# A change to a kernel

A Trainium2 kernel in raw Bass. Each change is traced through the code before it is run; then its result is given, and at the end why.

## The inputs

From the reference program:

~~~python
kernel_name = 'mk_perceiver_d1_seqx_r4_7f30c4'
~~~

The reference program's inputs, by name, type and shape:

~~~text
x: float32 [16, 64, 256]
ctx_1024: float32 [16, 1024, 256]
L0_xattn_cos: float32 [1024, 32]
L0_xattn_sin: float32 [1024, 32]
L0_xattn_ln_lat_g: float32 [256]
L0_xattn_ln_lat_b: float32 [256]
L0_xattn_ln_ctx_g: float32 [256]
L0_xattn_ln_ctx_b: float32 [256]
L0_xattn_Wq: float32 [256, 1024]
L0_xattn_Wkv: float32 [256, 2048]
L0_xattn_Wo: float32 [1024, 256]
L0_xattn_bo: float32 [256]
L0_attn_Wqkv: float32 [768, 256]
L0_attn_bqkv: float32 [768]
L0_attn_Wout: float32 [256, 256]
L0_attn_bout: float32 [256]
L0_attn_proj: float32 [16, 16, 64]
L0_ffn_Wg: float32 [256, 8]
L0_ffn_W1: float32 [8, 256, 1024]
L0_ffn_b1: float32 [8, 1024]
L0_ffn_W2: float32 [8, 1024, 256]
L0_ffn_b2: float32 [8, 256]
~~~

## The kernel

This version passes the check below. Parts that the changes do not touch are left out, as marked.

~~~python
from contextlib import ExitStack
import numpy as np
import concourse.bass as bass
from concourse import mybir
F32 = mybir.dt.float32
F32R = mybir.dt.float32r
U32 = mybir.dt.uint32
I32 = mybir.dt.int32
ALU = mybir.AluOpType
ACT = mybir.ActivationFunctionType
P = 128
B, N, D = 16, 64, 256
S = 1024
H, DH = 16, 64
HALF = DH // 2
INNER = H * DH
KC = D // P
PAIRS = H // 2
ST = S // P
TOK = B * N
TT = TOK // P
STEPS = B * PAIRS
QUADS = STEPS // 4
HT = ST // 2
HALF_S = S // 2
TILES = B * ST
# ... lines 27 to 32 left out
E = 8
# ... lines 34 to 40 left out
AH, AD, AM = 16, 16, 64
# ... lines 42 to 44 left out
def build(nc, x, ctx_1024, cos, sin, lat_g, lat_b, ctx_g, ctx_b, Wq, Wkv, Wo, bo, Wqkv, bqkv, Wout, bout, proj,
          Wg, W1, b1, W2, b2, out):
    with ExitStack() as ctx:
        def sem(name):
            return ctx.enter_context(nc.semaphore(name))
        def sb(name, shape, dt=F32, scope=ctx):
            return scope.enter_context(nc.sbuf_tensor(name, shape, dt))
        ident = sb("ident", [P, P])
        consts = sb("consts", [P, 8])
        vecs = sb("vecs", [P, 4, KC])
        bcol = sb("bcol", [P, KC, HALF])
        l_parts = sb("l_parts", [P, 4])
        g_last = sb("g_last", [P, 1])
        bst = sb("bst", [P, 2, 6])
        mv = sb("mv", [P, 2, 2])
        ve = sb("ve", [P, 2])
        rstd = sb("rstd", [P, 2])
# ... lines 62 to 78 stand in the diff
        before = sb("before", [P, TT + 1, E])
        numbers = sb("numbers", [P, 1])
        wg = sb("wg", [P, KC, E])
        cvec = sb("cvec", [P, 2])
        xattn = ctx.enter_context(ExitStack())
# ... lines 84 to 86 left out
        ctab = sb("ctab", [P, S], F32, xattn)
        stab = sb("stab", [P, S], F32, xattn)
        ct = sb("ct", [P, 3, 2, KC, HALF_S], F32R, xattn)
        xc = sb("xc", [P, 3, 2, HT, D], F32R, xattn)
        with ExitStack() as first:
# ... lines 92 to 97 left out
            xl_st6 = sb("xl_st6", [P, TT, 6], F32, first)
            xl_mom = sb("xl_mom", [P, TT, 2], F32, first)
            xl_vpe = sb("xl_vpe", [P, TT], F32, first)
# ... lines 101 to 110 left out
        kw = sb("kw", [P, 2, S], F32, xattn)
        kr = sb("kr", [P, 2, S], F32, xattn)
# ... lines 113 to 175 left out
        wo = sb("wo", [P, PAIRS, D], F32, lin)
# ... lines 177 to 185 left out
        w2_hi, w2_lo, h_lo = (w2_hi_0, w2_hi_1), (w2_lo_0, w2_lo_1), (h_lo_0, h_lo_1)
        xs = sb("xs", [P, XB, D + 2], F32, lin)
        gb2 = sb("gb2", [P, 2, D], F32, lin)
# ... lines 189 to 194 stand in the diff
        psK, psS = flat[:, 0:1024], flat[:, 1024:2048]
        psZ, psT, psO = (bank[:, 4], bank[:, 6]), bank[:, 5], (bank[:, 5, D:D + 4 * N], bank[:, 7, 0:4 * N])
        heads = bank[:, 2:4].rearrange("p h (t n) -> p h t n", n=N)
# ... lines 198 to 203 left out
        vec2_ld, wout_ld, misc_ld, b2_ld, proj_ld = (sem(n) for n in ("vec2_ld", "wout_ld", "misc_ld", "b2_ld", "proj_ld"))
# ... lines 205 to 213 left out
        vbd_ones = sem("vbd_ones")
# ... lines 215 to 229 left out
        xl_nmr_done, xl_norm_act = sem("xl_nmr_done"), sem("xl_norm_act")
        latT_ps, latT_done, latT_dve = sem("latT_ps"), sem("latT_done"), sem("latT_dve")
# ... lines 232 to 239 stand in the diff
        s_ps, exp_done, clamp_done, p_hi_done, p_lo_done = sem("s_ps"), sem("exp_done"), sem("clamp_done"), sem("p_hi_done"), sem("p_lo_done")
        z_ps, zt_done, o_ps, o_half, o_sum, o_done = (
            sem(n) for n in ("z_ps", "zt_done", "o_ps", "o_half", "o_sum", "o_done"))
        part_hi_done, part_lo_done, h_split = sem("part_hi_done"), sem("part_lo_done"), sem("h_split")
        y_ps, y_done, bo_ld, x2_ld, xbo_done = (sem(n) for n in ("y_ps", "y_done", "bo_ld", "x2_ld", "xbo_done"))
        def wait(eng, s, count):
            if count > 0:
                eng.wait_ge(s, count)
        def there(j):
            return 0 <= j < STEPS
        def due(j, first):
            return j >= first and (j - first) % 4 == 0 and (j - first) // 4 < QUADS
        def expert_of(eng, g):
# ... lines 253 to 258 stand in the diff
            return [j % PAIRS // 4 * 4 + j % 2 * 2 + a for a in range(2)]
        def last_key(h):
            return h // 2 * PAIRS + 5 + h % 2 * 2
        def step_part(whole, j):
            return whole[:, j // 2 % 2, j % 2].rearrange("p t c -> p (t c)")
        def quad_cols(n):
            return n // 2 * N, n % 2 * 4
        def hT(g, f):
            return raw[:, 1, g % 2 * 4 + f // 2, f % 2 * ROWS:(f % 2 + 1) * ROWS]
# ... lines 268 to 289 left out
        def _(sp):
            def context(b, i):
                tiles = slice(2 * i, 2 * i + 2)
                sp.dma_start(raw[:, b % 2, tiles], ctx_1024[b].rearrange("(p t) d -> p t d", t=ST)[:, tiles]).then_inc(ctx_ld[i], 16)
            sp.dma_start(cs_raw[:, 0], cos.rearrange("(p t) i -> p t i", t=ST)).then_inc(cs_ld, 16)
            sp.dma_start(cs_raw[:, 1], sin.rearrange("(p t) i -> p t i", t=ST)).then_inc(cs_ld, 16)
            for i in range(2):
                half = slice(i * TT // 2, (i + 1) * TT // 2)
# ... lines 298 to 302 left out
            for i in range(ST // 2):
                context(0, i)
            sp.dma_start(wk_raw[:], kv[:, :, 0:INNER]).then_inc(wk_ld, 16)
            sp.dma_start(wv[:], kv[:, :, INNER:2 * INNER]).then_inc(wv_ld, 16)
            sp.dma_start(w_last[:], Wkv[D - 1, INNER:2 * INNER].partition_broadcast(P)).then_inc(w_last_ld, 16)
            sp.dma_start(g_last[:], ctx_g[D - 1:D].partition_broadcast(P)).then_inc(w_last_ld, 16)
            sp.wait_ge(latT_ps, TT)
            for i in range(ST // 2):
# ... lines 311 to 330 stand in the diff
                    wait(sp, o_done, n)
                    sp.dma_start(l_parts[:], zt[P - 1:P, KC - 1].rearrange("o (p e) -> o p e", e=4)).then_inc(lsum_ld, 16)
                if due(j, 7):
                    n = (j - 7) // 4
                    sp.wait_ge(o_sum, 2 * n + 2)
                    sp.dma_start(l_rows.rearrange("q h (p e) -> (q h p) e", e=4), l_parts[:]).then_inc(lsum_ld, 16)
                if due(j, 8):
                    n = (j - 8) // 4
                    sp.wait_ge(lsum_ld, 64 * n + 32)
                    for h in range(2):
                        sp.dma_start(lsum[h * DH:(h + 1) * DH, :].rearrange("p (q c) -> p q c", q=2), l_rows[:, h].partition_broadcast(DH)).then_inc(lsum_ld, 16)
# ... lines 342 to 351 stand in the diff
            for i in range(2):
                sp.dma_start(wv[P - 1:P, KC - 1, i * 512:(i + 1) * 512], bias_rows[HALF * i:HALF * i + 1, :]).then_inc(bias_ld, 16)
            for j in range(STEPS + 5):
                step(j)
                if ST <= j < ST + AH:
                    h = j - ST
                    r = h % 8 * AD
                    if h == 0:
                        sp.wait_ge(feat_w_zero, 1)
                    sp.dma_start(feat_w[r:r + AD, h // 8, h % 2 * AM:(h % 2 + 1) * AM], proj[h]).then_inc(proj_ld, 16)
                if j in (STEPS - 14, STEPS - 12):
# ... lines 363 to 380 stand in the diff
                    sp.dma_start(wo[:, half], Wo.rearrange("(g p) n -> p g n", p=P)[:, half]).then_inc(wo_ld, 16)
            sp.wait_ge(ku_done, 2 * STEPS)
            sp.dma_start(v_bias[:], bqkv[2 * D:3 * D].partition_broadcast(P)).then_inc(misc_ld, 16)
# ... lines 384 to 386 left out
            def accumulate_from(t):
                sp.wait_ge(x2_done, t + 1)
                sp.dma_start(acc[t * P:(t + 1) * P, :], raw[:, 0, t]).then_inc(acc_st, 16)
# ... lines 390 to 396 left out
            sp.dma_start(b2_all[:], b2.partition_broadcast(P)).then_inc(b2_ld, 16)
# ... lines 398 to 402 left out
            def rows_in(g):
                at = sp.value_load(group_at[0:1, g:g + 1], min_val=0, max_val=E * TOK)
# ... lines 405 to 436 left out
        def _(pool):
# ... lines 438 to 443 left out
            pool.iota(fill[:, D:D + 1], [[1, 1]], base=TOK, channel_multiplier=1, allow_small_or_imprecise_dtypes=True).then_inc(fill_done, 1)
            pool.wait_ge(consts_done, 1)
# ... lines 446 to 457 stand in the diff
                pool.wait_ge(xl_stats, (c + 1) * TT // 2)
                pool.tensor_tensor(xl_vpe[:, t], xl_mom[:, t, 1], eps, ALU.add).then_inc(xl_var, 1)
                pool.wait_ge(xl_var, 3 * c + 1)
                pool.tensor_tensor(xl_sum[:, t], xl_vpe[:, t], eps, ALU.mult).then_inc(xl_var, 1)
                pool.wait_ge(xl_var, 3 * c + 2)
                pool.tensor_tensor(xl_vpe[:, t], xl_sum[:, t], xl_mom[:, t, 1], ALU.add).then_inc(xl_var, 1)
                pool.wait_ge(xl_var, 3 * c + 3)
                pool.tensor_tensor(xl_rsd[:, t], xl_vpe[:, t], consts[:, 2:3].to_broadcast([P, TT // 2]), ALU.pow).then_inc(xl_rstd, 1)
                pool.wait_ge(xl_rstd, c + 1)
                pool.tensor_tensor(xl_sum[:, t], xl_mom[:, t, 0], xl_rsd[:, t], ALU.mult).then_inc(xl_nmr_done, 1)
                pool.wait_ge(xl_nmr_done, 2 * c + 1)
                pool.tensor_scalar(xl_nmr[:, t], xl_sum[:, t], -1.0, None, ALU.mult).then_inc(xl_nmr_done, 1)
            def step(j):
                if there(j + 1):
                    i = (j + 1) % 2
                    pool.wait_ge(ku_done, 2 * (j + 2))
                    if j >= 0:
# ... lines 475 to 485 stand in the diff
                    pool.wait_ge(x_hi_done, j + 5)
                    pool.tensor_tensor(xc[:, n, 1, t, 0:D - 1], raw[:, (j + 4) // ST % 2, (j + 4) % ST, 0:D - 1], xc[:, n, 0, t, 0:D - 1].bitcast(F32),
                                       ALU.subtract).then_inc(x_lo_done, 1)
            def constants():
# ... lines 490 to 494 left out
                pool.wait_ge(mask_done, 1)
                pool.affine_select(out=square[:], in_=square[:], compare_op=ALU.is_ge, fill=0.0, base=0,
# ... lines 497 to 510 stand in the diff
                pool.wait_ge(l_var[c], t + 1)
                pool.tensor_tensor(rsd[:, c, t:t + 1], vpe[:, c, t:t + 1], cvec[:, 0:1], ALU.pow).then_inc(l_rstd[c], 1)
            def output_bias(t):
                if t == 0:
                    pool.wait_ge(bo_ld, 32)
                pool.wait_ge(xn_done[0], t + 1)
                pool.tensor_tensor(raw[:, 0, t], raw[:, 0, t], bout_all[:], ALU.add).then_inc(x1b_done, 1)
# ... lines 518 to 553 left out
        def _(act):
            for f, tab in enumerate((ctab, stab)):
                act.wait_ge(tab_ps, f + 1)
                act.copy(tab[:], (psK, psS)[f]).then_inc(tab_done, 1)
            act.wait_ge(tab_ps, 3)
            act.copy(vecs[:].rearrange("p v k -> p (v k)"), psZ[0][:, 0:4 * KC]).then_inc(vec_done, 1)
            def lat_turned(t):
                act.wait_ge(latT_ps, t + 1)
                for k in range(1 if t < TT // 2 else KC):
                    last = act.activation(latT[:, k, t * P:(t + 1) * P], lat_bank(t, k), ACT.Identity,
                                          bias=vecs[:, 1, k:k + 1], scale=vecs[:, 0, k:k + 1])
                last.then_inc(latT_done, 1)
            def key_weights(k):
                act.wait_ge(wk_ld, 16)
                act.copy(wk_hi[:, k], wk_raw[:, k]).then_inc(wk_hi_done, 1)
            def biases():
                act.wait_ge(bias_ps, 1)
                act.copy(bias_rows[:], bank[0:DH, 4, :]).then_inc(bias_done, 1)
            def step(j):
                if there(j):
# ... lines 574 to 584 stand in the diff
                    if due(j, 5 + c):
                        n = (j - 5 - c) // 4
                        act.wait_ge(z_ps, 4 * n + 3 + c)
                        wait(act, o_ps, n)
                        if n == 0:
                            act.wait_ge(wv_done, 2)
                        if c == KC - 1:
                            wait(act, lsum_ld, 64 * n)
                        act.copy(zt[:, c], psZ[c]).then_inc(zt_done, 1)
                if due(j, 7):
                    n = (j - 7) // 4
                    act.wait_ge(o_ps, n + 1)
                    wait(act, o_done, n)
                    act.copy(o_part[:], psO[1]).then_inc(o_half, 1)
                if there(j):
                    act.wait_ge(clamp_done, j + 1)
                    wait(act, z_ps, j // 2 * 2 - 2)
                    act.copy(step_part(p_hi, j), pr[:]).then_inc(p_hi_done, 1)
                if there(j + 4):
                    n, t = tile_at(j + 4)
                    act.wait_ge(xhat_done, j + 5)
                    if t == 0 and j + 4 >= 3 * HT:
# ... lines 607 to 623 stand in the diff
                act.wait_ge(q_ps, PAIRS * c + g + 1)
                act.copy(qo[:, g, c * 512:(c + 1) * 512], q_bank(g, c)).then_inc(q_act, 1)
            def latents_high(u):
                act.wait_ge(latT_done, TT // 2 + u + 1)
                act.copy(lat_part(0, u), latT[:, :, (TT // 2 + u) * P:(TT // 2 + u + 1) * P]).then_inc(part_hi_done, 1)
            def latents_normalised(t):
                act.wait_ge(xl_nmr_done, 2 * (t // (TT // 2)) + 2)
                act.activation(xl[:, t], xl[:, t], ACT.Identity, bias=xl_nmr[:, t:t + 1], scale=xl_rsd[:, t:t + 1]).then_inc(xl_norm_act, 1)
# ... lines 632 to 636 left out
            act.copy(bcol[:], vecs[:, 3].unsqueeze(2).to_broadcast([P, KC, HALF])).then_inc(vec_done, 1)
# ... lines 638 to 640 left out
            for n in range(PAIRS // 2):
                act.copy(wq_high(n), wq_raw[:, :, n * 2 * P:(n + 1) * 2 * P]).then_inc(part_hi_done, 1)
# ... lines 643 to 772 left out
        def _(dve):
# ... lines 774 to 784 left out
            for t in range(TT):
                if t % (TT // 2) == 0:
                    dve.wait_ge(x_ld[t // (TT // 2)], 16)
                dve.bn_stats(xl_st6[:, t], xl[:, t]).then_inc(xl_bn, 1)
                dve.wait_ge(xl_bn, t + 1)
                dve.bn_aggr(xl_mom[:, t], xl_st6[:, t]).then_inc(xl_stats, 1)
            dve.wait_ge(xl_rstd, 1)
            for t in range(2):
                dve.tensor_scalar(xl[:, t], xl[:, t], xl_mom[:, t, 0:1], xl_rsd[:, t:t + 1], ALU.subtract, ALU.mult).then_inc(xl_norm, 1)
            dve.wait_ge(vec_done, 1)
            for u in range(TT // 2):
                dve.wait_ge(latT_ps, u + 1)
                dve.tensor_scalar(latT[:, 1, u * P:(u + 1) * P], lat_bank(u, 1), vecs[:, 0, 1:2], vecs[:, 1, 1:2], ALU.mult, ALU.add).then_inc(latT_dve, 1)
            def key_weights(k):
                dve.wait_ge(wk_ld, 16)
                dve.wait_ge(wk_hi_done, k + 1)
                dve.tensor_tensor(wk_lo[:, k], wk_raw[:, k], wk_hi[:, k].bitcast(F32), ALU.subtract).then_inc(wk_lo_done, 1)
            def value_weights(k):
                rows = slice(0, P if k == 0 else P - 1)
                dve.scalar_tensor_tensor(out=wv[rows, k], in0=wv[rows, k], scalar=vecs[rows, 2, k:k + 1], in1=w_last[rows, :],
                                         op0=ALU.mult, op1=ALU.subtract).then_inc(wv_done, 1)
# ... lines 806 to 833 stand in the diff
                    dve.tensor_scalar(pr[:], pr[:], LOW, HIGH, ALU.max, ALU.min).then_inc(clamp_done, 1)
            def outputs(j):
                if due(j, 7):
                    n = (j - 7) // 4
                    dve.wait_ge(o_half, n + 1)
                    dve.tensor_tensor(o_part[:], psO[0], o_part[:], ALU.add).then_inc(o_sum, 1)
                    dve.wait_ge(lsum_ld, 64 * n + 16)
                    dve.reciprocal(l_parts[:], l_parts[:]).then_inc(o_sum, 1)
            def divided(j):
                if due(j, 9):
                    n = (j - 9) // 4
                    at, g = quad_cols(n)
                    dve.wait_ge(o_sum, 2 * n + 1)
                    dve.wait_ge(lsum_ld, 64 * n + 64)
                    dve.tensor_tensor(qo[:, g:g + 4, at:at + N], o_part[:].rearrange("p (g n) -> p g n", n=N),
                                      lsum[:].rearrange("p (g n) -> p g n", n=N), ALU.mult).then_inc(o_done, 1)
            def weights_low(j):
                if there(j):
                    dve.wait_ge(p_hi_done, j + 1)
                    wait(dve, z_ps, j // 2 * 2 - 2)
                    dve.tensor_tensor(step_part(p_lo, j), pr[:], step_part(p_hi, j).bitcast(F32), ALU.subtract).then_inc(p_lo_done, 1)
            def keys_turned(j, a):
                if there(j + 2):
                    i, f = j % 2, (j + 2) % 4 // 2
                    cols, places = slice(a * 512, (a + 1) * 512), slice(f * HALF_S, (f + 1) * HALF_S)
# ... lines 859 to 872 stand in the diff
                counted(j)
                moments_taken(j)
                clamped(j)
                keys_turned(j, 0)
# ... lines 877 to 882 stand in the diff
                if t % 2 == 0:
# ... lines 884 to 891 stand in the diff
                dve.tensor_tensor(wq_low(n), wq_raw[:, :, n * 2 * P:(n + 1) * 2 * P], wq_high(n).bitcast(F32), ALU.subtract).then_inc(part_lo_done, 1)
            def latents_low(u):
                dve.wait_ge(part_hi_done, PAIRS // 2 + u + 1)
                dve.tensor_tensor(lat_part(1, u), latT[:, :, (TT // 2 + u) * P:(TT // 2 + u + 1) * P], lat_part(0, u).bitcast(F32),
                                  ALU.subtract).then_inc(part_lo_done, 1)
# ... lines 897 to 926 left out
            def values(t):
# ... lines 928 to 931 left out
                for b in range(2):
                    rows, at = slice(b * N, (b + 1) * N), b * (AD + 1)
# ... lines 934 to 995 left out
            def constants():
# ... lines 997 to 1006 left out
                dve.tensor_scalar(group_full[:], iota[:, 0:TOK // ROWS], float(ROWS), float(ROWS), ALU.mult, ALU.add)
                for k in range(TOPK):
                    dve.scalar_tensor_tensor(out=xn_all[:, k, :, D], in0=iota[:, 0:TT], scalar=float(P), in1=numbers[:].to_broadcast([P, TT]),
                                             op0=ALU.mult, op1=ALU.add)
            for j in range(STEPS):
                step(j)
                if j == 2:
                    dve.wait_ge(q_ps, 2 * PAIRS)
# ... lines 1015 to 1017 left out
                if j == 3:
                    dve.wait_ge(bias_ps, 1)
# ... lines 1020 to 1029 stand in the diff
            projected(0)
            projected(1)
            normalise(0, 0)
# ... lines 1033 to 1036 left out
            def group_experts(rows_of, thresholds, op, first, n, done, early=None):
                k = TOK // ROWS
                ranks = iota[:, 0:n].unsqueeze(2).to_broadcast([P, n, E])
                dve.tensor_tensor(n_over[:], rows_of.unsqueeze(2).to_broadcast([P, E, k]), thresholds[:].unsqueeze(1).to_broadcast([P, E, k]),
                                  op).then_inc(count_done, 1)
                dve.wait_ge(count_done, done + 1)
                dve.tensor_reduce(n_exp[:, 0], n_over[:], mybir.AxisListType.X, ALU.add).then_inc(count_done, 1)
                dve.wait_ge(count_done, done + 2)
                if early is not None:
                    dve.tensor_tensor(n_exp[:, 0], n_exp[:, 0], early, ALU.add).then_inc(count_done, 1)
# ... lines 1047 to 1200 left out
        def _(pe):
# ... lines 1202 to 1222 left out
            def scores(j):
                if there(j):
                    pe.wait_ge(kr_done, j + 1)
                    wait(pe, exp_done, j)
                    at = j // PAIRS * N
                    for t in range(HT):
                        for a, g in enumerate(pairs_of(j)):
                            for c in range(2):
                                cols = slice(a * 512 + t * P + c * N, a * 512 + t * P + (c + 1) * N)
                                for h in range(2):
                                    rows = slice(h * DH, (h + 1) * DH)
                                    last = pe.matmul(heads[c * N:(c + 1) * N, h, t * 2 + a], kr[rows, j % 2, cols], qo[rows, g, at:at + N],
                                                     start=True, stop=True)
                    last.then_inc(s_ps, 1)
            def keys(j):
                if there(j):
                    h = half_of(j)
                    for a, g in enumerate(pairs_of(j)):
                        w = slice(g * P, (g + 1) * P)
                        wait(pe, ku_done, 2 * (j - 1) + a + 1)
                        if a == 0:
                            pe.wait_ge(ct_lo_done, HT * (h + 1))
                        parts = [(l, r, k) for k in range(KC) for l, r in ((wk_hi, 0), (wk_hi, 1), (wk_lo, 0))]
                        for m, (l, r, k) in enumerate(parts):
# ... lines 1247 to 1257 stand in the diff
            def sums(j):
                if there(j):
# ... lines 1260 to 1262 left out
                    cols = slice(c * P, (c + 1) * P)
                    pe.wait_ge(p_lo_done, 2 * h + 2)
                    pe.wait_ge(x_lo_done, HT * (h // 4 * 2 + f + 1))
                    if f == 0:
                        wait(pe, zt_done, 2 * (n - 1) + c + 1)
                    if j == 0:
                        pe.wait_ge(consts_done, 1)
                        pe.wait_ge(q_act, 2 * PAIRS - 1)
                    if slot_ == 2:
                        pe.wait_ge(consts_done, 2)
                    parts = [(t, l, r) for t in range(HT) for l, r in ((0, p_hi), (1, p_hi), (0, p_lo))]
                    for m, (t, l, r) in enumerate(parts):
                        last = pe.matmul(psZ[c], xc[:, slot_, l, t, cols], r[:, i, :, t], start=(f == 0 and m == 0), stop=(f == 1 and m == len(parts) - 1),
                                         skip_group_check=True)
                    last.then_inc(z_ps, 1)
            def outputs(j):
                if due(j, 7):
# ... lines 1280 to 1288 stand in the diff
                    if n == 0:
                        pe.wait_ge(wv_done, 2)
                        pe.wait_ge(bias_ld, 32)
                        pe.wait_ge(q_act, 2 * PAIRS)
                    for i in range(4):
                        g = quad_cols(n)[1] + i
                        for k in range(KC):
                            for r in range(2):
                                rows = slice(r * DH, (r + 1) * DH)
                                for h in range(2):
                                    last = pe.matmul(psO[r][h * DH:(h + 1) * DH, i * N:(i + 1) * N], wv[rows, k, g * P + h * DH:g * P + (h + 1) * DH],
                                                     zt[rows, k, (i // 2 * 4 + h * 2 + i % 2) * N:(i // 2 * 4 + h * 2 + i % 2 + 1) * N], start=(k == 0), stop=(k == KC - 1))
# ... lines 1301 to 1362 left out
            pe.wait_ge(q_act, 2 * PAIRS - 3)
# ... lines 1364 to 1368 left out
            def weights_turned(n):
                if n:
                    pe.wait_ge(lw_done, n)
                if n == 0:
                    pe.wait_ge(vec_done, 3)
                    pe.wait_ge(wout_ld, 64)
                if n in (2, 5):
                    pe.wait_ge(wqkv_ld[n // 5], 16)
                for k in range(KC):
                    w, c = (wout_raw, n) if n < 2 else (wqkv_raw, n - 2)
                    last = pe.transpose(psT[:, k * P:(k + 1) * P], w[:, c, k * P:(k + 1) * P], ident[:])
# ... lines 1380 to 1386 stand in the diff
                    weights_turned(j - STEPS + 7)
                if STEPS - 5 <= j <= STEPS:
                    if due(j, 7):
                        pe.wait_ge(o_sum, (j - 7) // 4 * 2 + 1)
                    weights_turned(j - STEPS + 7)
            def project_heads(t, first, end):
                if first == 0 and t == 0:
                    pe.wait_ge(ku_done, 2 * STEPS)
# ... lines 1395 to 1452 left out
            def products(t):
                pe.wait_ge(f_done, 2 * (t + 1))
                for g in range(APAIRS):
                    for b in range(2):
                        for h in range(2):
                            rows, cols = slice(h * AM, (h + 1) * AM), slice(b * N, (b + 1) * N)
# ... lines 1459 to 1646 left out
~~~

## The check

Each version is built for the chip and then run in the instruction-level simulator with its race detector on. The run must end, and the outputs must be finite and agree with the reference within bounds. A version can fail by a data race, a semaphore race, a deadlock, NaN or inf, wrong values, a read of memory that it has not written, or a refusal by the build. The simulator fills memory that was never written with NaN and refuses most reads of bytes that still belong to an earlier tile.

## Change 1, to the kernel above

~~~diff
--- before.py
+++ after.py
@@ -62,17 +62,18 @@
         shift = sb("shift", [P, 2])
         raw = sb("raw", [P, 2, ST, D])
         fill = sb("fill", [P, D + 2])
+        with ExitStack() as turning:
+            xt = sb("xt", [P, D // HALF, HT, HALF], F32, turning)
+            ctf = sb("ctf", [P, KC, HALF_S], F32, turning)
         wout_raw = sb("wout_raw", [P, KC, D])
         bo_all = sb("bo_all", [P, D])
-        with ExitStack() as turning:
-            ctf = sb("ctf", [P, KC, P], F32, turning)
         bout_all = sb("bout_all", [P, D])
+        with ExitStack() as middle:
+            vbd = sb("vbd", [P, 2, AH, 2 * (AD + 1)], F32, middle)
+        h_lo_0 = sb("h_lo_0", [P, 2 * AH * 2 * (AD + 1)], F32R)
         vec_rows2 = sb("vec_rows2", [E * FT + 4, P])
         vecs2 = sb("vecs2", [P, E * FT + 4])
         feat_w = sb("feat_w", [P, 2, P])
-        with ExitStack() as middle:
-            vbd = sb("vbd", [P, 2, AH, 2 * (AD + 1)], F32, middle)
-        h_lo_0 = sb("h_lo_0", [P, 2 * AH * 2 * (AD + 1)], F32R)
         square = sb("square", [P, P])
         ones = sb("ones", [P, P])
         iota = sb("iota", [P, GT])
@@ -189,6 +190,7 @@
         ys = sb("ys", [P, 2, D], F32, lin)
         x_slots = nc.dram_tensor("x_slots", [E * TOK + ROWS, D + 2], F32, kind="Internal").ap()
         l_rows = nc.dram_tensor("l_rows", [2, 2, P], F32, kind="Internal").ap()
+        x_turned = nc.dram_tensor("x_turned", [KC, P, HALF_S], F32, kind="Internal").ap()
         acc = out.rearrange("b n d -> (b n) d")
         bank = ctx.enter_context(nc.psum_tensor("bank", [P, 8, 512], F32))
         flat = bank[:].rearrange("p a b -> p (a b)")
@@ -232,8 +234,8 @@
         wk_hi_done, wk_lo_done = sem("wk_hi_done"), sem("wk_lo_done")
         crep_done, tab_ps, tab_done = sem("crep_done"), sem("tab_ps"), sem("tab_done")
         q_ps, q_act = sem("q_ps"), sem("q_act")
-        bn_done, stats_done, var_done, rstd_done, shift_done, xhat_done = (
-            sem(n) for n in ("bn_done", "stats_done", "var_done", "rstd_done", "shift_done", "xhat_done"))
+        stats_done, rstd_done, shift_done, xhat_done = (sem(n) for n in ("stats_done", "rstd_done", "shift_done", "xhat_done"))
+        xt_done, xt_moved = sem("xt_done"), sem("xt_moved")
         xT_ps, ctf_done, ct_hi_done, ct_lo_done, x_hi_done, x_lo_done = sem("xT_ps"), sem("ctf_done"), sem("ct_hi_done"), sem("ct_lo_done"), sem("x_hi_done"), sem("x_lo_done")
         k_ps, kw_done, ku_done, kr_done = sem("k_ps"), sem("kw_done"), sem("ku_done"), sem("kr_done")
         sw_ld = [sem(f"sw_ld{i}") for i in range(2)]
@@ -253,6 +255,10 @@
             return eng.value_load(group_expert[0:1, g:g + 1], min_val=0, max_val=E - 1)
         def tile_at(n):
             return n // HT % 3, n % HT
+        def tile_cols(whole, t):
+            return whole.rearrange("p k (i t s) -> p k i t s", t=HT, s=HALF)[:, :, :, t]
+        def by_tile(whole):
+            return whole.rearrange("p (t i s) -> p t i s", t=HT, s=HALF)
         def half_of(j):
             return 2 * (j // PAIRS) + j % 4 // 2
         def pairs_of(j):
@@ -311,20 +317,28 @@
                 context(1, i)
             sp.wait_ge(fill_done, 2)
             sp.dma_start(x_slots[E * TOK:, :], fill[:]).then_inc(fill_st, 16)
-            for r in range(KC):
-                for h in range(2):
-                    sp.dma_start(wout_raw[:, r, h * P:(h + 1) * P].rearrange("p (g d) -> p g d", d=AD),
-                                 Wout[r * P:(r + 1) * P, :].rearrange("p (g h d) -> p h g d", h=2, d=AD)[:, h]).then_inc(wout_ld, 16)
             sp.dma_start(vec_rows2[0:E * FT, :], b1.rearrange("e (f p) -> (e f) p", p=P)).then_inc(vec2_ld, 16)
             sp.dma_start(vec_rows2[E * FT:, :], bqkv[0:2 * D].rearrange("(r p) -> r p", p=P)).then_inc(vec2_ld, 16)
             sp.dma_start(wg[:], Wg.rearrange("(k p) e -> p k e", p=P)).then_inc(misc_ld, 16)
             def step(j):
+                if due(j, 1) and (j + 7) // 4 < 2 * B:
+                    h = (j + 7) // 4
+                    sp.wait_ge(xt_done, HT * (h - 1))
+                    wait(sp, xt_moved, 80 * (h - 2))
+                    for i in range(4):
+                        sp.dma_start(x_turned[:, :, i * P:(i + 1) * P].rearrange("c (k p) s -> p (c k) s", p=HALF),
+                                     xt[i * HALF:(i + 1) * HALF].rearrange("p k t s -> p k (t s)")).then_inc(xt_moved, 16)
                 if there(j + 2):
                     i = j % 2
                     sp.wait_ge(kw_done, 2 * (j + 3))
                     for r in range(4):
                         to, of = r * HALF, (r ^ 1) * HALF
                         sp.dma_start(ksw[to:to + HALF, i], kw[of:of + HALF, i]).then_inc(sw_ld[i], 16)
+                if due(j, 1) and (j + 7) // 4 < 2 * B:
+                    h = (j + 7) // 4
+                    sp.wait_ge(xt_moved, 80 * (h - 2) + 64)
+                    wait(sp, ct_lo_done, HT * h)
+                    sp.dma_start(ctf[:], x_turned.rearrange("c p s -> p c s")).then_inc(xt_moved, 16)
                 if due(j, 6):
                     n = (j - 6) // 4
                     sp.wait_ge(zt_done, 2 * n + 2)
@@ -342,10 +356,13 @@
                 if there(j):
                     o = j % 2 * N
                     sp.dma_start(x_slots[j * N:(j + 1) * N, :], fill[o:o + N, :]).then_inc(fill_st, 16)
-                if j >= 0 and j % 2 == 0 and j // PAIRS + 2 < B:
-                    sp.wait_ge(xT_ps, j + 2)
-                    sp.wait_ge(x_lo_done, j + 2)
-                    context(j // PAIRS + 2, j % PAIRS // 2)
+                if j >= -2 and j % 2 == 0 and (j + 2) // PAIRS + 2 < B:
+                    if j + 2 < ST:
+                        sp.wait_ge(xT_ps, j + 4)
+                    else:
+                        sp.wait_ge(xt_done, j + 4 - ST)
+                    sp.wait_ge(x_lo_done, j + 4)
+                    context((j + 2) // PAIRS + 2, (j + 2) % PAIRS // 2)
             for j in range(-2, 0):
                 step(j)
             sp.wait_ge(bias_done, 1)
@@ -363,18 +380,20 @@
                     i = (j - STEPS + 14) // 2
                     half = slice(i * TT // 2, (i + 1) * TT // 2)
                     sp.wait_ge(x_lo_done, TILES - 2 * ST + (i + 1) * HT)
-                    sp.wait_ge(xT_ps, TILES - 2 * ST + (i + 1) * HT)
+                    sp.wait_ge(xt_done, TILES - 3 * ST + (i + 1) * HT)
                     sp.dma_start(raw[:, 0, half], x.rearrange("b n d -> (b n) d").rearrange("(t p) d -> p t d", p=P)[:, half]).then_inc(x2_ld, 16)
-                if j == STEPS - 13:
+                if j == STEPS - 10:
+                    for r in range(KC):
+                        for h in range(2):
+                            sp.dma_start(wout_raw[:, r, h * P:(h + 1) * P].rearrange("p (g d) -> p g d", d=AD),
+                                         Wout[r * P:(r + 1) * P, :].rearrange("p (g h d) -> p h g d", h=2, d=AD)[:, h]).then_inc(wout_ld, 16)
                     sp.dma_start(bo_all[:], bo.partition_broadcast(P)).then_inc(bo_ld, 16)
+                    sp.dma_start(bout_all[:], bout.partition_broadcast(P)).then_inc(bo_ld, 16)
                 if j in (STEPS - 9, STEPS - 6):
                     i = (j - STEPS + 9) // 3
                     sp.wait_ge(x_lo_done, TILES - ST + 3 * (i + 1))
-                    sp.wait_ge(xT_ps, TILES - ST + 3 * (i + 1))
+                    sp.wait_ge(xt_done, TILES - 2 * ST + 3 * (i + 1))
                     sp.dma_start(wqkv_raw[:, 3 * i:3 * i + 3], Wqkv.rearrange("(r p) c -> p r c", p=P)[:, 3 * i:3 * i + 3]).then_inc(wqkv_ld[i], 16)
-                if j == STEPS - 7:
-                    sp.wait_ge(ct_lo_done, TILES)
-                    sp.dma_start(bout_all[:], bout.partition_broadcast(P)).then_inc(bo_ld, 16)
                 if j in (STEPS - 5, STEPS - 4):
                     half = slice((j - STEPS + 5) * PAIRS // 2, (j - STEPS + 6) * PAIRS // 2)
                     sp.wait_ge(z_ps, STEPS - PAIRS)
@@ -446,12 +465,6 @@
             pool.memset(feat_w[:], 0.0).then_inc(feat_w_zero, 1)
             pool.memset(cvec[:, 0:1], -0.5)
             pool.memset(cvec[:, 1:2], EPS)
-            pool.memset(vbd[:], 0.0).then_inc(vbd_ones, 1)
-            pool.wait_ge(vbd_ones, 1)
-            for b in range(2):
-                at = b * (AD + 1) + AD
-                pool.memset(vbd[b * N:(b + 1) * N, :, :, at:at + 1], 1.0).then_inc(vbd_ones, 1)
-                pool.wait_ge(vbd_ones, b + 2)
             for c in range(2):
                 t = slice(c * TT // 2, (c + 1) * TT // 2)
                 eps = consts[:, 3:4].to_broadcast([P, TT // 2])
@@ -475,11 +488,11 @@
                         pool.wait_ge(clamp_done, j + 1)
                     pool.wait_ge(sw_ld[i], ((j + 1) // 2 + 1) * 64)
                     pool.tensor_tensor(kr[:, i], kr[:, i], ksw[:, i], ALU.add).then_inc(kr_done, 1)
-                if there(j + 11) and j + 11 >= ST:
-                    i = (j + 11) % 2
-                    pool.wait_ge(stats_done, j + 12)
-                    pool.tensor_tensor(ve[:, i:i + 1], mv[:, i, 1:2], consts[:, 3:4], ALU.add).then_inc(var_done, 1)
-                    pool.wait_ge(var_done, j + 12)
+                if there(j + 13) and j + 13 >= ST:
+                    i = (j + 13) % 2
+                    pool.wait_ge(stats_done, 2 * (j + 14))
+                    pool.tensor_tensor(ve[:, i:i + 1], mv[:, i, 1:2], consts[:, 3:4], ALU.add).then_inc(rstd_done, 1)
+                    pool.wait_ge(rstd_done, 2 * (j + 13) + 1)
                     pool.tensor_tensor(rstd[:, i:i + 1], ve[:, i:i + 1], consts[:, 2:3], ALU.pow).then_inc(rstd_done, 1)
                 if there(j + 4):
                     n, t = tile_at(j + 4)
@@ -497,14 +510,22 @@
                                    pattern=[[1, P]], channel_multiplier=-1).then_inc(mask_done, 1)
             for c in range(2):
                 t = slice(c * ST // 2, (c + 1) * ST // 2)
-                pool.wait_ge(stats_done, (c + 1) * ST // 2)
+                pool.wait_ge(stats_done, (c + 1) * ST)
                 pool.wait_ge(xl_norm_act, (2, 6)[c])
-                pool.tensor_tensor(xl_vpe[:, t], xl_mom[:, t, 1], consts[:, 3:4].to_broadcast([P, ST // 2]), ALU.add).then_inc(var_done, ST // 2)
-                pool.wait_ge(var_done, (c + 1) * ST // 2)
+                pool.tensor_tensor(xl_vpe[:, t], xl_mom[:, t, 1], consts[:, 3:4].to_broadcast([P, ST // 2]), ALU.add).then_inc(rstd_done, ST // 2)
+                pool.wait_ge(rstd_done, (2 * c + 1) * ST // 2)
                 pool.tensor_tensor(xl_rsd[:, t], xl_vpe[:, t], consts[:, 2:3].to_broadcast([P, ST // 2]), ALU.pow).then_inc(rstd_done, ST // 2)
             constants()
-            for j in range(-4, STEPS):
+            for j in range(-5, STEPS):
                 step(j)
+                if j == STEPS - 8:
+                    pool.wait_ge(ct_lo_done, TILES)
+                    pool.memset(vbd[:], 0.0).then_inc(vbd_ones, 1)
+                    pool.wait_ge(vbd_ones, 1)
+                    for b in range(2):
+                        at = b * (AD + 1) + AD
+                        pool.memset(vbd[b * N:(b + 1) * N, :, :, at:at + 1], 1.0).then_inc(vbd_ones, 1)
+                        pool.wait_ge(vbd_ones, b + 2)
             def moment_scale(c, t):
                 pool.wait_ge(l_stats[c], t + 1)
                 pool.tensor_tensor(vpe[:, c, t:t + 1], mom[:, c, t, 1:2], cvec[:, 1:2], ALU.add).then_inc(l_var[c], 1)
@@ -574,11 +595,11 @@
                     act.wait_ge(s_ps, j + 1)
                     wait(act, p_lo_done, j)
                     act.activation(pr_by_head, heads_by_tile, ACT.Exp, scale=SCALE).then_inc(exp_done, 1)
-                if there(j + 10) and j + 10 >= ST:
-                    i = (j + 10) % 2
-                    x_ = raw[:, (j + 10) // ST % 2, (j + 10) % ST]
-                    act.wait_ge(shift_done, j + 11 - ST)
-                    if j + 10 == ST:
+                if there(j + 12) and j + 12 >= ST:
+                    i = (j + 12) % 2
+                    x_ = raw[:, (j + 12) // ST % 2, (j + 12) % ST]
+                    act.wait_ge(shift_done, j + 13 - ST)
+                    if j + 12 == ST:
                         act.wait_ge(xhat_done, ST)
                     act.activation(x_, x_, ACT.Identity, bias=shift[:, i:i + 1], scale=rstd[:, i:i + 1]).then_inc(xhat_done, 1)
                 for c in range(KC):
@@ -607,17 +628,25 @@
                         h = (j + 4) // HT - 3
                         act.wait_ge(z_ps, h // 2 * PAIRS + h % 2 * 2 + 6)
                     act.copy(xc[:, n, 0, t, 0:D - 1], raw[:, (j + 4) // ST % 2, (j + 4) % ST, 0:D - 1]).then_inc(x_hi_done, 1)
-                if there(j + 9):
+                if 0 <= j + 9 < ST:
                     n, t = tile_at(j + 9)
                     act.wait_ge(xT_ps, j + 10)
-                    wait(act, ct_lo_done, j + 9)
                     for k in range(KC):
-                        last = act.activation(ctf[:, k], psT[:, k * P:(k + 1) * P], ACT.Identity, bias=vecs[:, 3, k:k + 1], scale=vecs[:, 2, k:k + 1])
+                        last = act.activation(tile_cols(ctf[:], t)[:, k], psT[:, k * P:(k + 1) * P].rearrange("p (i s) -> p i s", s=HALF), ACT.Identity,
+                                              bias=vecs[:, 3, k:k + 1], scale=vecs[:, 2, k:k + 1])
                     last.then_inc(ctf_done, 1)
-                    if t == 0 and j + 9 >= 3 * HT:
-                        act.wait_ge(k_ps, 2 * last_key((j + 9) // HT - 3) + 2)
                     act.wait_ge(ctf_done, j + 10)
-                    act.copy(ct[:, n, 0, :, t * P:(t + 1) * P], ctf[:]).then_inc(ct_hi_done, 1)
+                    act.copy(tile_cols(ct[:, n, 0], t), tile_cols(ctf[:], t)).then_inc(ct_hi_done, 1)
+                if due(j, 2) and (j + 6) // 4 < 2 * B:
+                    h = (j + 6) // 4
+                    act.wait_ge(xt_moved, 80 * (h - 1))
+                    for k in range(KC):
+                        last = act.activation(ctf[:, k], ctf[:, k], ACT.Identity, bias=vecs[:, 3, k:k + 1], scale=vecs[:, 2, k:k + 1])
+                    last.then_inc(ctf_done, 1)
+                    if h >= 3:
+                        act.wait_ge(k_ps, 2 * last_key(h - 3) + 2)
+                    act.wait_ge(ctf_done, ST + h - 1)
+                    act.copy(ct[:, h % 3, 0], ctf[:]).then_inc(ct_hi_done, HT)
                 if j >= STEPS - 8:
                     late_turns(j)
             def queries(g, c):
@@ -806,28 +835,35 @@
             def normalised(j):
                 if 0 <= j + 10 < ST:
                     n = j + 10
-                    dve.wait_ge(rstd_done, n + 1)
+                    dve.wait_ge(rstd_done, (n // HT + 1) * ST)
                     dve.tensor_scalar(raw[:, 0, n], raw[:, 0, n], xl_mom[:, n, 0:1], xl_rsd[:, n:n + 1], ALU.subtract, ALU.mult).then_inc(xhat_done, 1)
             def shifts(j):
-                if ST <= j + 10 and there(j + 10):
-                    i = (j + 10) % 2
-                    dve.wait_ge(rstd_done, j + 11)
-                    if j + 10 >= ST + 2:
-                        dve.wait_ge(xhat_done, j + 9)
+                if ST <= j + 12 and there(j + 12):
+                    i = (j + 12) % 2
+                    dve.wait_ge(rstd_done, 2 * (j + 13))
+                    if j + 12 >= ST + 2:
+                        dve.wait_ge(xhat_done, j + 11)
                     dve.scalar_tensor_tensor(out=shift[:, i:i + 1], in0=mv[:, i, 0:1], scalar=-1.0, in1=rstd[:, i:i + 1],
                                              op0=ALU.mult, op1=ALU.mult).then_inc(shift_done, 1)
             def counted(j):
-                if ST <= j + 11 and there(j + 11):
-                    n = j + 11
+                if ST <= j + 13 and there(j + 13):
+                    n = j + 13
                     b, t = n // ST, n % ST
                     if t % 2 == 0:
                         dve.wait_ge(ctx_ld[t // 2], 16 * (b + 1))
-                    dve.bn_stats(bst[:, n % 2], raw[:, b % 2, t]).then_inc(bn_done, 1)
+                    dve.bn_stats(bst[:, n % 2], raw[:, b % 2, t]).then_inc(stats_done, 1)
             def moments_taken(j):
+                if ST <= j + 13 and there(j + 13):
+                    i = (j + 13) % 2
+                    dve.wait_ge(stats_done, 2 * (j + 13) + 1)
+                    dve.bn_aggr(mv[:, i], bst[:, i]).then_inc(stats_done, 1)
+            def blocks_turned(j):
                 if ST <= j + 11 and there(j + 11):
-                    i = (j + 11) % 2
-                    dve.wait_ge(bn_done, j + 12)
-                    dve.bn_aggr(mv[:, i], bst[:, i]).then_inc(stats_done, 1)
+                    n = j + 11
+                    dve.wait_ge(xhat_done, n + 1)
+                    if n % HT == 0:
+                        wait(dve, xt_moved, 80 * (n // HT - 3) + 64)
+                    dve.transpose(xt[:, :, n % HT], raw[:, n // ST % 2, n % ST].rearrange("p (k s) -> p k s", s=HALF)).then_inc(xt_done, 1)
             def clamped(j):
                 if there(j):
                     dve.wait_ge(exp_done, j + 1)
@@ -859,14 +895,18 @@
                     dve.wait_ge(k_ps, 2 * (j + 2) + a + 1)
                     if a == 0:
                         wait(dve, s_ps, j + 1)
-                    dve.tensor_tensor(kw[:, i, cols], psK[:, cols], stab[:, places], ALU.mult).then_inc(kw_done, 1)
-                    dve.tensor_tensor(kr[:, i, cols], psK[:, cols], ctab[:, places], ALU.mult).then_inc(ku_done, 1)
+                    keys_ = psK[:, cols].rearrange("p (i t s) -> p t i s", t=HT, s=HALF)
+                    dve.tensor_tensor(by_tile(kw[:, i, cols]), keys_, by_tile(stab[:, places]), ALU.mult).then_inc(kw_done, 1)
+                    dve.tensor_tensor(by_tile(kr[:, i, cols]), keys_, by_tile(ctab[:, places]), ALU.mult).then_inc(ku_done, 1)
             def context_low(j):
-                if there(j + 9):
+                if 0 <= j + 9 < ST:
                     n, t = tile_at(j + 9)
-                    cols = slice(t * P, (t + 1) * P)
                     dve.wait_ge(ct_hi_done, j + 10)
-                    dve.tensor_tensor(ct[:, n, 1, :, cols], ctf[:], ct[:, n, 0, :, cols].bitcast(F32), ALU.subtract).then_inc(ct_lo_done, 1)
+                    dve.tensor_tensor(tile_cols(ct[:, n, 1], t), tile_cols(ctf[:], t), tile_cols(ct[:, n, 0], t).bitcast(F32), ALU.subtract).then_inc(ct_lo_done, 1)
+                if due(j, 2) and (j + 6) // 4 < 2 * B:
+                    h = (j + 6) // 4
+                    dve.wait_ge(ct_hi_done, HT * (h + 1))
+                    dve.tensor_tensor(ct[:, h % 3, 1], ctf[:], ct[:, h % 3, 0].bitcast(F32), ALU.subtract).then_inc(ct_lo_done, HT)
             def step(j):
                 normalised(j)
                 shifts(j)
@@ -877,6 +917,7 @@
                 keys_turned(j, 1)
                 outputs(j)
                 weights_low(j)
+                blocks_turned(j)
                 divided(j)
                 context_low(j)
             for t in range(ST):
@@ -884,8 +925,8 @@
                     dve.wait_ge(ctx_ld[t // 2], 16)
                 if t % HT == 0:
                     dve.wait_ge(xl_nmr_done, 2 * (t // HT) + 2)
-                dve.bn_stats(xl_st6[:, t], raw[:, 0, t]).then_inc(bn_done, 1)
-                dve.wait_ge(bn_done, t + 1)
+                dve.bn_stats(xl_st6[:, t], raw[:, 0, t]).then_inc(stats_done, 1)
+                dve.wait_ge(stats_done, 2 * t + 1)
                 dve.bn_aggr(xl_mom[:, t], xl_st6[:, t]).then_inc(stats_done, 1)
             def query_weights_low(n):
                 dve.wait_ge(part_hi_done, n + 1)
@@ -1020,10 +1061,10 @@
                     dve.wait_ge(bias_done, 2)
                     value_weights(0)
                     value_weights(1)
-                if STEPS - 10 <= j < STEPS - 2:
-                    t = j - STEPS + 10
+                if STEPS - 8 <= j < STEPS:
+                    t = j - STEPS + 8
                     if t == 0:
-                        dve.wait_ge(bo_ld, 16)
+                        dve.wait_ge(bo_ld, 32)
                         dve.wait_ge(x2_ld, 32)
                     dve.tensor_tensor(raw[:, 0, t], raw[:, 0, t], bo_all[:], ALU.add).then_inc(xbo_done, 1)
             dve.wait_ge(xbo_done, TT)
@@ -1247,11 +1288,9 @@
                             last = pe.matmul(psK[:, a * 512:(a + 1) * 512], l[:, k, w], ct[:, h % 3, r, k], start=(m == 0), stop=(m == len(parts) - 1))
                         last.then_inc(k_ps, 1)
             def turn_context(j):
-                if there(j):
+                if 0 <= j < ST:
                     pe.wait_ge(xhat_done, j + 1)
                     wait(pe, ctf_done, j)
-                    if due(j - 9, 7):
-                        pe.wait_ge(o_sum, (j - 16) // 4 * 2 + 1)
                     for k in range(KC):
                         last = pe.transpose(psT[:, k * P:(k + 1) * P], raw[:, j // ST % 2, j % ST, k * P:(k + 1) * P], ident[:])
                     last.then_inc(xT_ps, 1)
@@ -1280,9 +1319,9 @@
                     n = (j - 7) // 4
                     pe.wait_ge(zt_done, 2 * n + 2)
                     wait(pe, o_sum, 2 * n - 1)
-                    if j + 8 < TILES:
-                        pe.wait_ge(ctf_done, j + 9)
-                    else:
+                    if n == 0:
+                        pe.wait_ge(ctf_done, ST)
+                    if j >= STEPS - 8:
                         pe.wait_ge(lw_done, min(j - STEPS + 7, 8))
                     if j == STEPS + 3:
                         pe.wait_ge(xnT_done, 1)
@@ -1380,7 +1419,7 @@
                 last.then_inc(lw_ps, 1)
             def late_turns(j):
                 if j == STEPS - 8:
-                    pe.wait_ge(ct_lo_done, TILES)
+                    pe.wait_ge(o_sum, (j - 8) // 4 * 2 + 1)
                     pe.wait_ge(vec2_ld, 32)
                     pe.transpose(psT[:, 0:E * FT + 4], vec_rows2[:], ident[0:E * FT + 4, 0:E * FT + 4]).then_inc(tab_ps, 1)
                 if j in (STEPS - 7, STEPS - 6):
~~~

### Trace

1. The hunks, in the diff's order.
 - SBUF: `xt` (new) and a larger `ctf` go into `turning`. `wout_raw`, `bo_all`, `bout_all`, `vbd`, `h_lo_0` and `vec_rows2` are reordered behind it.
 - DRAM: `x_turned` is new.
 - Semaphores: `bn_done` folds into `stats_done` and `var_done` into `rstd_done`. `xt_done` and `xt_moved` are new.
 - Helpers `tile_cols` and `by_tile` are new.
 - sp: stores of `xt`, the `ctf` load, earlier context loads, and later `wout_raw`, `bo_all` and `bout_all` loads.
 - pool: `vbd` memsets move to j = STEPS-8, variance moves to j+13, and the loop starts at -5.
 - act: xhat activation moves to j+12. Per-tile `ctf` work covers only tiles below ST, and halves follow.
 - dve: shifts j+12, counted and moments j+13, new `blocks_turned` j+11, `context_low` split, keys read permuted, xbo later.
 - pe: `turn_context` only for tiles below ST, with changed waits on bank 5.

2. Space and overlays. `xt` is 8*4*32*4 = 4096 bytes and `ctf` is 2*512*4 = 4096. After `turning` closes, `wout_raw` 2048 + `bo_all` 1024 + `bout_all` 1024 = 4096 cover `xt`. `vbd` is 2*16*34*4 = 4352 and covers `ctf`, so `vec_rows2` starts at 8448, clear of both. Are the late writers ordered? The sp loads at j = 118 come after step 117, where sp waited `xt_moved` for 80*29+64, so every `xt` read is done. The `vbd` memset waits `ct_lo_done` for 128, after the last `ctf` reader. Both overlays close.

3. Is the permutation consistent? The DVE transpose works on 32x32 blocks, as the Trainium skill says of the Vector engine, so `xt[32q+s, k, t, p]` holds token 32q+p, feature 32k+s. The four stores put column `i*128+t*32+s` in `x_turned`, which is the (i t s) order that `tile_cols` gives the first eight tiles. `keys_` reads (i t s) as t i s, and `by_tile` writes t i s contiguously. The values agree.

4. `xt_moved` counts. Half h = 2 at sp j = 1 adds 64, then 80 with the load. The load is issued only after 64 is reached, and the next half's stores only after the load's 80, so each wait has one meaning. `blocks_turned` for h = 3 (j = 1) waits 64; act for h = 2 (j = 2) waits 80. At the last trip, h = 31, j = 117 and 118, they match too. No race here.

5. Merged counts. Tile n gives `stats_done` 2n+1 and 2n+2. The pool prologue waits 8 and 16. `rstd_done` goes 4, 8, 12, 16, and `normalised` waits 8 or 16. Tile 8 then waits 17 in pool and 18 in `shifts`. These fit.

6. Is `rstd[:, n%2]` rewritten while act still reads it for n-2? Pool handles n at step n-13. The previous pool step waits `x_hi_done` for n-9, which act raises in its step n-14, after the activation of tile n-2. For n = 10 this is act step -4. Closed by that wait.

7. Bank 5. `outputs` at n = 0 waits `ctf_done` for 8, so act's reads of `psT` are over. At j = 120 `late_turns` waits `o_sum` for 57, the DVE read of `psO[0]` for n = 28. Closed.

8. Context reload. At sp j = -2, b = 2, i = 0 overwrites tiles 0 and 1 after `xT_ps` 2 and `x_lo_done` 2. At j = 6, tiles 8 and 9 are overwritten after `xt_done` 2 and `x_lo_done` 10. The x load at j = 114 waits `xt_done` 108, which is tile 115. These are right.

9. Prologue order on act after the move from j+10 to j+12. The lines are `if j + 12 == ST:` and `act.wait_ge(xhat_done, ST)`. They now run at act step j = -4, where the wait is for `xhat_done` 8. Who raises 8? The first eight increments come from `normalised(j)` on DVE, one per step for tile j+10. Tile 7 belongs to DVE step -3. After DVE step -4 the count is 7. Act's own activation also increments `xhat_done`, but it stands behind this wait.

10. Can DVE reach step -3 while act stands in step -4? DVE step -4 runs `normalised` (tile 6), `shifts` (tile 8), `counted` and `moments_taken` (tile 9), and at its end `context_low(-4)`. There j+9 = 5 is below ST, so it executes `dve.wait_ge(ct_hi_done, j + 10)`, a wait for 6. Is `ct_hi_done` 6 available without act step -4? Act raises it once per step for tile j+9: steps -9 to -5 give tiles 0 to 4, count 5. The sixth is `act.copy(tile_cols(ct[:, n, 0], t), ...)` for tile 5, in act step -4, printed after the xhat activation.

11. The cycle: act step -4 waits for `normalised` of tile 7 in DVE step -3; DVE step -4 waits for act's copy of tile 5 in act step -4. Both queues issue in order, since the Trainium skill gives ScalarE and VectorE as strict FIFO. Before the change the act wait ran at step -2, when DVE step -3 needed only `ct_hi_done` 7 from act step -3, so it could be met.

12. Could an unprinted line break the cycle? The negative-step loops are left out. `normalised` and `context_low` are both printed inside one `step(j)`, and a separate call to `normalised` would count its tile twice. With steps in ascending order the wait cannot be met. No other engine is shown raising `ct_hi_done` or `xhat_done`.

13. Weighing. Layout, permutation, DMA counts and late overlays hold on the printed lines. The wait for `xhat_done` 8 at act step -4 is stuck on every schedule, early in the prologue and before any output. The forecast is a hang, with some doubt kept for the omitted prologue lines.

Verdict before the run: it deadlocks (chance of passing: 6 in 100).

### Result

The version deadlocked.

~~~text
DeadlockException: Deadlock detected!
simulate(): machine quiescent with 37 timeline(s) still parked — deadlock:
  core 0 I-11825: parked on SemWait { wait: SyncWait { sync_type: semaphore, id: 226, ant_name: Some("ctf_done"), wait_mode: sem_ge_imm, wait_value: Some(6), wait_reg: None }, receive_overhead_ns: 29 }
  core 0 I-2385: parked on SemWait { wait: SyncWait { sync_type: semaphore, id: 229, ant_name: Some("x_hi_done"), wait_mode: sem_ge_imm, wait_value: Some(1), wait_reg: None }, receive_overhead_ns: 35 }
  core 0 I-3994: parked on SemWait { wait: SyncWait { sync_type: semaphore, id: 222, ant_name: Some("xhat_done"), wait_mode: sem_ge_imm, wait_value: Some(8), wait_reg: None }, receive_overhead_ns: 8 }
[cut]
~~~

## Trying a fix

Steps 9 to 11 found it: the message's `xhat_done` 8 is act step -4, and `x_hi_done` 1 is pool step -4 behind it. `ctf_done` 6 is PE's tile 6. Normalising tile 7 in DVE step -4, before `context_low`, breaks the cycle and keeps the count's order.

~~~diff
--- before.py
+++ after.py
@@ -834,8 +834,8 @@
                                          op0=ALU.mult, op1=ALU.subtract).then_inc(wv_done, 1)
             def normalised(j):
-                if 0 <= j + 10 < ST:
-                    n = j + 10
-                    dve.wait_ge(rstd_done, (n // HT + 1) * ST)
-                    dve.tensor_scalar(raw[:, 0, n], raw[:, 0, n], xl_mom[:, n, 0:1], xl_rsd[:, n:n + 1], ALU.subtract, ALU.mult).then_inc(xhat_done, 1)
+                if 0 <= j + 10 < ST - 1:
+                    for n in range(j + 10, j + 11 if j + 10 < ST - 2 else ST):
+                        dve.wait_ge(rstd_done, (n // HT + 1) * ST)
+                        dve.tensor_scalar(raw[:, 0, n], raw[:, 0, n], xl_mom[:, n, 0:1], xl_rsd[:, n:n + 1], ALU.subtract, ALU.mult).then_inc(xhat_done, 1)
             def shifts(j):
                 if ST <= j + 12 and there(j + 12):
~~~

DVE step -4 now starts with tiles 6 and 7, so `xhat_done` reaches 8 before `context_low` waits for `ct_hi_done` 6. The act activation stays ahead of `x_hi_done`, which keeps the `rstd` reuse ordered. Tile 7's inputs are ready at `rstd_done` 16. The negative-step loops are likely plain ascending calls. A second fault in the new half-wise pipeline or the late overlays remains the main risk. Chance of passing: 77 in 100.

The patched version passed the check.

The run confirms that the wait for 8 can now be met and that no second fault appears in the simulator; the patched version was not run on a chip. The patch cures the fault. It adds no wait and keeps the change whole, and tile 7 merely shares DVE step -4 with tile 6. The plain ascending negative-step loops of act and DVE remain the forecast's guess at left-out lines, though the pass agrees with it.

## Why change 1 failed

The deciding rule is the code's own order of waits: an engine that waits in its queue cannot reach the increment that its peer needs, and the Trainium skill gives ScalarE and VectorE as strict FIFO. Before the change, `act.wait_ge(xhat_done, ST)` ran at act step -2, after act step -4 had raised the sixth `ct_hi_done`. A chip would therefore hang too (not run).

The trace in hindsight. Steps 9 to 11 decided it, and they hold. Step 1 is false in one item: it lists the `bout_all` load as later, but that load moves earlier, from `STEPS - 7` to `STEPS - 10`; the verdict does not rest on it. Step 12 rested on the left-out loops of act and DVE over negative steps (those of sp and pool are printed), assuming ascending order, and the result agrees with it. The pass of the patched version likewise supports, in simulation only, the closings of the layout, `xt_moved`, overlay and bank checks in steps 2 to 8, though no run tested any of them alone.

To carry over. When a pipeline stage is moved earlier by some steps, recount each wait it carries, one-time prologue waits included: the producer's engine must reach the increment without first waiting for something that stands behind the moved wait.
